# A change to a kernel

A Trainium2 kernel in raw Bass. Each change is traced through the code before it is run; then its result is given, and at the end why.

## The inputs

From the reference program:

~~~python
kernel_name = 'mk_gnn_preln_d4_gnn_r32_43f6e4'
~~~

The reference program's inputs, by name, type and shape:

~~~text
x: float32 [1250, 128]
src: int32 [21250]
dst: int32 [21250]
edge_attr_16: float32 [21250, 16]
edge_weight1: float32 [21250, 1]
L0_gnn_batch_num: int32 [8]
L0_gnn_W1: float32 [128, 128]
L0_gnn_W2: float32 [128, 128]
L0_gnn_Wo: float32 [128, 128]
L0_gnn_Wn: float32 [128, 128]
L0_gnn_gamma: float32 [128]
L0_gnn_beta: float32 [128]
L1_gnn_W_w: float32 [128, 128]
L1_gnn_W_b: float32 [128]
L1_gnn_a_w: float32 [4, 64]
L1_gnn_a_b: float32 [4]
L2_gnn_weights: float32 [5, 128, 256]
L2_gnn_atts: float32 [5, 2, 256]
L2_gnn_biases: float32 [5, 128]
L2_gnn_edge_ws: float32 [5, 256, 16]
L2_gnn_edge_bs: float32 [5, 256]
L3_gnn_W_in: float32 [128, 128]
L3_gnn_b_in: float32 [128]
L3_gnn_W1: float32 [128, 256]
L3_gnn_b1: float32 [256]
L3_gnn_W2: float32 [256, 128]
L3_gnn_b2: float32 [128]
L3_gnn_clearance: float32 [1]
~~~

## The kernel

This version passes the check below. Parts that the changes do not touch are left out, as marked.

~~~python
from contextlib import ExitStack
import concourse.bass as bass
from concourse import mybir
F32 = mybir.dt.float32
BF16 = mybir.dt.bfloat16
F16 = mybir.dt.float16
I32 = mybir.dt.int32
ALU = mybir.AluOpType
ACT = mybir.ActivationFunctionType
AX_X = mybir.AxisListType.X
P = 128
BIG = 1.0e30
NA = 17
# ... lines 14 to 19 stand in the diff
    def __init__(self, eng, done, start=0):
        self.eng, self.done, self.start, self.n = eng, done, start, 0
    def step(self, ins):
        self.n += 1
        ins.then_inc(self.done, 1)
        self.eng.wait_ge(self.done, self.start + self.n)
class Lot:
    def __init__(self, area):
        self.area, self.at = area, 0
    def take(self, shape, dt=F32):
        n = 1
        for k in shape[1:]:
            n *= k
        size = mybir.dt.size(dt) * n
        view = self.area[0:shape[0], self.at // 2:(self.at + size) // 2].bitcast(dt)
        self.at += -(-size // 32) * 32
        assert self.at <= 2 * self.area.shape[1]
        names = "abcd"[:len(shape) - 1]
        return view.rearrange(f"p ({' '.join(names)}) -> p {' '.join(names)}", **dict(zip(names, shape[1:])))
class Graph:
    pass
class Stage:
# ... lines 42 to 44 left out
    def sem(self, name):
        self.used += 1
        return self.held.enter_context(self.nc.semaphore(name, num=self.first + self.used - 1))
# ... lines 48 to 55 left out
def graph_kernel(nc, a, out):
    N, D = a["x"].shape
    E = a["src"].shape[0]
    T = -(-N // P)
    LAST = N - (T - 1) * P
    NP = T * P
    EA = E + N
    UP = 125
    UE, UN = E // UP, N // UP
    UC = UE + UN
    assert UP * UE == E and UP * UN == N and UC % 10 == 0
    USED = (EA + T * (P - 1)) // P
    CH = -(-USED // RING) * RING
    G = 2
    GC = 96
    NCH = G * GC
# ... lines 72 to 77 left out
    AT = H2 * NA
    ATT0 = 5 * 512
    table = nc.dram_tensor("node_rows", [NP, HF2], F32).ap()
    table1 = nc.dram_tensor("node_rows_narrow", [NP, D], F32).ap()
    sorted_d = nc.dram_tensor("sorted_edges", [NCH * P, REC], F32).ap()
    ctx = ExitStack()
    with ctx:
        def sb(name, shape, dt=F32):
            return ctx.enter_context(nc.sbuf_tensor(name, shape, dt))
        ps = ctx.enter_context(nc.psum_tensor("ps", [P, 4096], F32))
        lane = sb("lane", [P, P])
        lane16 = sb("lane16", [P, P], BF16)
        part = sb("part", [P, 1])
        ident = sb("ident", [P, P])
        ident16 = sb("ident16", [P, P], F16)
        identb = sb("identb", [P, P], BF16)
# ... lines 94 to 97 left out
        tens = sb("tens", [P, 10])
        nodeid = sb("nodeid", [P, NP], F16)
        chunkid = sb("chunkid", [P, NCH])
        x = sb("x_sb", [P, T, D])
        h = sb("h_sb", [P, T, D])
        hT = sb("hT", [P, NP])
        wide = sb("wide", [P, T, HF2])
# ... lines 105 to 112 stand in the diff
        ring = sb("ring", [P, RING, HF2])
        slot_idx = sb("slot_idx", [P, RING], I32)
        scratch = sb("scratch", [P, 3600])
        carry_in = sb("carry_in", [4, 2, NCH])
# ... lines 117 to 119 left out
        logits = sb("logits", [P, NCH, 4])
        attr_part = sb("attr_part", [P, NCH, L * H2])
        w0 = logits[:].rearrange("p c h -> p (c h)")[:, 0:4 * D].rearrange("p (n d) -> p n d", n=4)
# ... lines 123 to 130 left out
        cols = sb("cols", [P, 8])
        g = Graph()
        g.nc, g.a, g.out, g.N, g.D, g.T = nc, a, out, N, D, T
        g.LAST, g.NP, g.E, g.EA, g.UP, g.UE = LAST, NP, E, EA, UP, UE
        g.UN, g.UC, g.CH, g.G, g.GC, g.NCH = UN, UC, CH, G, GC, NCH
        g.H1, g.F1, g.H2, g.F2, g.L, g.HF2 = H1, F1, H2, F2, L, HF2
        g.HID, g.STEPS, g.DT, g.AT, g.ATT0, g.table = HID, STEPS, DT, AT, ATT0, table
# ... lines 138 to 145 stand in the diff
        g.chunk_rows = sorted_d.rearrange("(c p) k -> p c k", p=P)
        g.got = [ctx.enter_context(nc.semaphore(f"gathered{k}")) for k in range(RING)]
        g.put = [ctx.enter_context(nc.semaphore(f"scattered{k}")) for k in range(2)]
        g.gathered = 0
        g.stage = Stage(nc)
        g.sem = g.stage.sem
        g.scan_a, g.scan_b = h[:].rearrange("p t d -> p (t d)"), hT[:]
# ... lines 153 to 164 left out
def constants(g):
    nc = g.nc
    made, split, xin = g.sem("const_made"), g.sem("const_dve"), g.sem("x_loaded")
    T, LAST, NP = g.T, g.LAST, g.NP
    with nc.Block(name="constants") as block:
        @block.gpsimd
        def _(pool):
            pool.iota(g.lane[:], [[1, P]], base=1, channel_multiplier=0, allow_small_or_imprecise_dtypes=True)
            pool.iota(g.lane16[:], [[1, P]], base=1, channel_multiplier=0, allow_small_or_imprecise_dtypes=True)
            pool.iota(g.part[:], [[0, 1]], base=1, channel_multiplier=1, allow_small_or_imprecise_dtypes=True)
            pool.iota(g.tens[:], [[1, T]], base=0, channel_multiplier=0, allow_small_or_imprecise_dtypes=True)
            pool.iota(g.nodeid[:], [[1, NP]], base=0, channel_multiplier=0, allow_small_or_imprecise_dtypes=True)
# ... lines 177 to 179 left out
        def _(dve):
            dve.memset(g.x[:, T - 1, :], 0.0).then_inc(split, 1)
# ... lines 182 to 184 left out
            for out, op in ((g.ident, ALU.is_equal), (g.ident16, ALU.is_equal), (g.identb, ALU.is_equal),
                            (g.upper, ALU.is_gt), (g.lower, ALU.is_lt)):
                dve.tensor_scalar(out[:], g.lane[:], g.part[:, 0:1], None, op)
        @block.sync
        def _(sp):
            sp.dma_start(g.x[:, 0:T - 1, :], g.a["x"][0:(T - 1) * P, :].rearrange("(t p) d -> p t d", p=P)).then_inc(xin, 16)
            sp.wait_ge(split, 1)
            sp.dma_start(g.x[0:LAST, T - 1, :], g.a["x"][(T - 1) * P:, :]).then_inc(xin, 16)
            sp.wait_ge(xin, 32)
def sort_edges(g):
    nc, a = g.nc, g.a
    UP, UC, UE, UN, T, NCH = g.UP, g.UC, g.UE, g.UN, g.T, g.NCH
    B = 5
    PAIRS = UC // (2 * B)
    rec, scr = g.rec, g.scratch
    s_in, s_self, s_dve = g.sem("sort_in"), g.sem("sort_self"), g.sem("sort_dve")
    s_hot, s_tr, s_ev = g.sem("sort_onehot"), g.sem("sort_transposed"), g.sem("sort_evacuated")
    s_cnt, s_base, s_look, s_rank = g.sem("sort_counted"), g.sem("sort_base"), g.sem("sort_looked"), g.sem("sort_ranked")
    s_zero, s_pos = g.sem("sort_zeroed"), g.sem("sort_positions")
# ... lines 204 to 210 stand in the diff
        digits_i = sb("digits_i", [P, 4, UC], I32)
        attr_in = sb("attr_in", [P, UE, 16])
        w_in = sb("w_in", [P, UE])
        dst16 = sb("dst16", [P, UC], F16)
        dstf = sb("dstf", [P, UC])
        dhi = sb("dhi", [P, UC, T], BF16)
        hot = sb("hot", [P, 2, B, P], BF16)
        before = sb("before", [P, UC, 2, T], BF16)
        rank = sb("rank", [P, UC])
        eqs = sb("eqs", [P, 2, B, P], BF16)
        pos = sb("pos", [P, UC], I32)
        posf = sb("posf", [P, UC])
        stage = sb("stage", [P, 2, RING, REC])
        stage_i = sb("stage_i", [P, 2, RING], I32)
        nch = sb("nch", [P, 6, T])
        nch_i = sb("nch_i", [P, T], I32)
        tilef = sb("tilef", [P, NCH])
        past = sb("past", [P, NCH, T])
        packed = sb("packed", [P, NCH // RING])
# ... lines 230 to 236 stand in the diff
            def _(sp):
                sp.dma_start(ends_i[0:UP, 1, 0:UE], a["dst"].rearrange("(p c) -> p c", c=UE)).then_inc(s_in, 16)
                sp.dma_start(ends_i[0:UP, 0, 0:UE], a["src"].rearrange("(p c) -> p c", c=UE)).then_inc(s_in, 16)
                sp.dma_start(w_in[0:UP, :], a["edge_weight1"].rearrange("(p c) o -> p (c o)", c=UE)).then_inc(s_in, 16)
                sp.dma_start(attr_in[0:UP], a["edge_attr_16"].rearrange("(p c) k -> p c k", c=UE)).then_inc(s_in, 16)
                sp.wait_ge(s_zero, 1)
                sp.dma_start(g.sorted_d.rearrange("(p c) k -> p (c k)", p=P),
                             rec[:].rearrange("p c k -> p (c k)")).then_inc(s_zero, 16)
                sp.wait_ge(s_zero, 17)
            @block.gpsimd
            def _(pool):
                for side in range(2):
                    last = pool.iota(ends_i[0:UP, side, UE:UC], [[1, UN]], base=0, channel_multiplier=UN)
                last.then_inc(s_self, 1)
                with pool.Fori(0, UC // (2 * RING)) as i:
                    for u in range(2):
                        pool.wait_ge(s_zero, 17)
                        pool.wait_ge(s_stage, 2 * i + u + 1)
                        pool.sem_inc(s_round, 1)
# ... lines 256 to 258 left out
                for u in range(2):
                    pool.wait_ge(s_put[u], 16 * RING * (UC // (2 * RING)))
            @block.vector
            def _(dve):
                c = Chain(dve, s_dve)
                dve.memset(rec[:], 0.0).then_inc(s_zero, 1)
                dve.wait_ge(s_in, 64)
                dve.wait_ge(s_self, 1)
                for side in range(2):
                    dve.tensor_scalar(digits_i[0:UP, 2 * side, :], ends_i[0:UP, side, :], 7, None, ALU.arith_shift_right)
                    last = dve.tensor_scalar(digits_i[0:UP, 2 * side + 1, :], ends_i[0:UP, side, :], P - 1, None, ALU.bitwise_and)
# ... lines 270 to 282 left out
                with dve.Fori(0, PAIRS) as i:
                    for u in range(2):
                        dve.wait_ge(s_cnt, 2 * i + u + 1)
                        dve.tensor_tensor(hot[0:UP, u], g.lane16[0:UP, :].unsqueeze(1).broadcast_to([UP, B, P]),
                                          rec[0:UP, bass.ds((2 * i + u) * B, B), R_DLO].unsqueeze(2).broadcast_to([UP, B, P]),
                                          ALU.is_equal).then_inc(s_hot, 1)
                dve.wait_ge(s_ev, 2 + 2 * PAIRS)
                for t in range(T):
                    last = dve.tensor_tensor_scan(cum[:, :, t], g.ones[:, 0:1].broadcast_to([P, UC]), cnt[:, :, t],
                                                  0.0, ALU.mult, ALU.add)
                last.then_inc(s_base, 1)
# ... lines 294 to 304 left out
                dve.tensor_tensor(before[:, :, 1], cum, before[:, :, 0], ALU.subtract).then_inc(s_base, 1)
# ... lines 306 to 332 left out
            def _(pe):
                pe.sem_inc(s_cnt, 2)
                pe.wait_ge(s_dve, 1)
                with pe.Fori(0, PAIRS) as i:
                    for u in range(2):
                        pe.wait_ge(s_hot, 2 * i + u + 1)
                        pe.wait_ge(s_ev, 2 * i + u + 1)
                        turned = bank[2 + u].bitcast(BF16)
                        for k in range(B):
                            pe.transpose(turned[:, k * P:k * P + UP], hot[0:UP, u, k, :], g.identb[0:UP, 0:UP])
                        for k in range(B):
                            mm = pe.matmul(bank[4 + u][:, k * T:(k + 1) * T], hot[0:UP, u, k, :],
                                           dhi[0:UP, bass.ds((2 * i + u) * B + k, 1), :].rearrange("p o t -> p (o t)"), start=True, stop=True)
                        mm.then_inc(s_cnt, 1)
                pe.wait_ge(s_base, 1)
                pe.wait_ge(s_ev, 2 + 2 * PAIRS)
                pe.matmul(bank[0][:, 0:T], g.upper[:], cum[:, UC - 1, :], start=True, stop=True)
                pe.matmul(bank[1][:, 0:T], g.ones[:], cum[:, UC - 1, :], start=True, stop=True).then_inc(s_look, 1)
                pe.sem_inc(s_rank, 2)
                pe.wait_ge(s_dst16, 1)
                pe.wait_ge(s_base, 2)
                with pe.Fori(0, PAIRS) as i:
                    for u in range(2):
                        pe.wait_ge(s_rank, 2 * i + u + 1)
                        for k in range(B):
# ... lines 358 to 361 left out
                            mm = pe.matmul(bank[2 + 3 * u + k // 4][0:UP, (k % 4) * P:(k % 4) * P + UP],
                                           dst16[0:UP, bass.ds(col, 1)].broadcast_to([UP, UP]), g.ident16[0:UP, 0:UP],
                                           start=True, stop=True)
                        mm.then_inc(s_look, 1)
            @block.scalar
            def _(act):
                act.sem_inc(s_ev, 2)
                act.wait_ge(s_in, 64)
                act.wait_ge(s_self, 1)
                act.copy(dst16[0:UP, :], ends_i[0:UP, 1, :]).then_inc(s_dst16, 1)
                with act.Fori(0, PAIRS) as i:
                    for u in range(2):
                        act.wait_ge(s_cnt, 2 * i + u + 3)
                        turned = bank[2 + u].bitcast(BF16)[:, 0:B * P].rearrange("p (c e) -> p c e", e=P)
                        act.copy(hotT[:, bass.ds((2 * i + u) * B, B), 0:UP], turned[:, :, 0:UP])
                        act.copy(cnt[:, bass.ds((2 * i + u) * B, B), :],
                                 bank[4 + u][:, 0:B * T].rearrange("p (c t) -> p c t", t=T)).then_inc(s_ev, 1)
                act.wait_ge(s_pos, 1)
                for u in range(2):
                    act.copy(stage_i[0:UP, u, :], pos[0:UP, u * RING:(u + 1) * RING])
                    act.copy(stage[0:UP, u], rec[0:UP, u * RING:(u + 1) * RING, :]).then_inc(s_stage, 1)
                with act.Fori(1, UC // (2 * RING)) as i:
                    for u in range(2):
                        act.wait_ge(s_put[u], 16 * RING * i)
                        act.copy(stage_i[0:UP, u, :], pos[0:UP, bass.ds((2 * i + u) * RING, RING)])
                        act.copy(stage[0:UP, u], rec[0:UP, bass.ds((2 * i + u) * RING, RING), :]).then_inc(s_stage, 1)
            weights(g, block, s_pos)
def sorted_views(g):
# ... lines 390 to 402 stand in the diff
    inner = lot.take([P, G, 4])
    near = lot.take([P, 2, NCH])
    with nc.Block(name="views") as block:
        @block.sync
        def _(sp):
            sp.dma_start(rec[:], g.chunk_rows).then_inc(s_rec, 16)
            sp.wait_ge(s_rec, 16)
        @block.vector
        def _(dve):
            c = Chain(dve, s_dve)
            dve.tensor_scalar(ends[:, 0, :], g.part[:, 0:1].broadcast_to([P, 4]), 1.0, None, ALU.is_equal)
            dve.tensor_scalar(ends[:, 1, :], g.part[:, 0:1].broadcast_to([P, 4]), float(P), None, ALU.is_equal)
            dve.wait_ge(s_rec, 16)
            dve.tensor_copy(g.idx[:, 0, :], rec[:, :, R_SRC])
# ... lines 417 to 436 stand in the diff
            fwd, bwd = g.reset[:, 0, 0], g.reset[:, 1, 0]
            for way, own, nxt, edge in ((fwd, slice(1, P), slice(0, P - 1), 0), (bwd, slice(0, P - 1), slice(1, P), P - 1)):
                dve.tensor_tensor(way[:, :, own], dstrow[0:GC, :, own], dstrow[0:GC, :, nxt], ALU.not_equal)
                last = dve.memset(way[:, :, edge:edge + 1], 1.0)
            c.step(last)
            for way in (fwd, bwd):
                last = dve.tensor_scalar(way, way, -BIG, None, ALU.mult)
            c.step(last)
# ... lines 445 to 447 left out
            for k in range(4):
                last = dve.tensor_reduce(inner[0:GC, :, k], fwd[:, :, 1:P], AX_X, ALU.min)
            last.then_inc(s_inner, 1)
# ... lines 451 to 454 left out
            for at in (slice(1, NCH), slice(0, NCH - 1)):
                last = dve.tensor_tensor(g.carry_in[:, 0 if at.start else 1, at], near[0:4, 0, 1:NCH], near[0:4, 1, 0:NCH - 1],
                                         ALU.not_equal)
            c.step(last)
# ... lines 459 to 463 left out
        def _(pe):
            pe.sem_inc(s_tr, 2)
            pe.wait_ge(s_dst, 1)
            for n in range(G):
                pe.transpose(bank[6][0:GC, n * P:(n + 1) * P], dstf[:, n * GC:(n + 1) * GC], g.ident[:]).then_inc(s_rows, 1) \
                    if n == G - 1 else pe.transpose(bank[6][0:GC, n * P:(n + 1) * P], dstf[:, n * GC:(n + 1) * GC], g.ident[:])
            for side in range(2):
                mm = pe.matmul(bank[7][0:4, side * NCH:(side + 1) * NCH], ends[:, side, :], dstf, start=True, stop=True)
            mm.then_inc(s_near, 1)
            with pe.Fori(0, BATCHES) as i:
# ... lines 474 to 483 stand in the diff
                tr = pe.transpose(bank[5][0:4, n * GC:(n + 1) * GC], inner[0:GC, n, :], g.ident[0:GC, 0:GC])
            tr.then_inc(s_carry, 1)
        @block.scalar
        def _(act):
            act.sem_inc(s_ev, 2)
# ... lines 489 to 498 stand in the diff
    bank = [g.ps[:, 512 * k:512 * k + 512] for k in range(8)]
    lot = Lot(g.scratch[:].bitcast(BF16))
    att = lot.take([P, L * H2 * 2 * F2])
# ... lines 502 to 504 left out
    rows = lot.take([P, P])
    NR = 2 * L * H2 + 4
    count = lot.take([P, 1], I32)
    prod = g.wide[:].rearrange("p t f -> p (t f)")
    LOADS = 19
    @block.sync
    def _(sp):
# ... lines 512 to 520 left out
        load(g.cols[:, 5:6], a["L3_gnn_clearance"].partition_broadcast(P))
        sp.wait_ge(free, 1)
        load(ewn[:, :, :, 0:NA - 1], a["L2_gnn_edge_ws"].rearrange("l (h f) k -> f l h k", h=H2))
        load(rows[0:L * H2, :], a["L2_gnn_edge_bs"].rearrange("l (h f) -> (l h) f", h=H2))
        load(rows[L * H2:2 * L * H2, :], a["L2_gnn_atts"].rearrange("l h f -> (l h) f")[:, F2:])
# ... lines 526 to 533 left out
    def _(dve):
# ... lines 535 to 539 left out
        for src, folded, vec in ((g.w1x, g.w1x, a1), (g.bias1, g.bias1, a1)):
# ... lines 541 to 546 left out
        for l in range(L):
            for side in range(2):
                at = (l * 2 + side) % 4 * HF2
                part = prod[:, at:at + HF2].rearrange("p (h f) -> p h f", h=H2)
# ... lines 551 to 563 left out
    def _(pe):
        pe.wait_ge(s_in, 16 * LOADS)
        pe.transpose(bank[3][:, 0:NR], rows[0:NR, :], g.ident[0:NR, 0:NR]).then_inc(s_col, 1)
        pe.wait_ge(s_ewn, 1)
        for l in range(L):
            tr = pe.transpose(bank[l // 4][0:AT, (l % 4) * D:(l % 4) * D + D],
                              ewn[:, l].rearrange("p h k -> p (h k)"), g.ident[:])
        tr.then_inc(s_turn, 1)
        for l in range(L):
            for hd in range(H2):
                mm = pe.matmul(bank[2][0:NA, l * H2 + hd:l * H2 + hd + 1], ewn[:, l, hd, :], attj[:, l, hd:hd + 1],
                               start=True, stop=True)
        mm.then_inc(s_v, 1)
def attribute_logits(g):
    nc, L, H2, NCH = g.nc, g.L, g.H2, g.NCH
    q = {n: g.sem(f"attr_{n}") for n in ("weights", "staged", "turned", "copied", "products", "taken")}
    bank = [g.ps[:, 512 * k:512 * k + 512] for k in range(8)]
    B, ROWS = 4, 32
    PAIRS = NCH // (2 * B)
    lot = Lot(g.scratch[:].bitcast(BF16))
# ... lines 584 to 597 left out
            def take(n, u):
                dve.wait_ge(q["products"], n + 1)
                dve.tensor_copy(g.attr_part[:, bass.ds(n * B, B), :],
                                bank[6 + u][:, 0:B * L * H2].rearrange("p (c q) -> p c q", c=B)).then_inc(q["taken"], 1)
# ... lines 602 to 638 left out
    nc, T, D = g.nc, g.T, g.D
# ... lines 640 to 664 left out
def turn_nodes(g, pe, turned, banks=0):
    for t in range(g.T):
        tr = pe.transpose(g.ps[:, 512 * banks + t * P:512 * banks + (t + 1) * P], g.h[:, t, :], g.ident[:])
        if t % 4 == 3 or t == g.T - 1:
            tr.then_inc(turned, 1)
def turn_copies(g, act, turned, banks=0, start=0):
# ... lines 671 to 673 left out
        last = act.copy(g.hT[:, at:to], g.ps[:, 512 * banks + at:512 * banks + to])
# ... lines 675 to 677 left out
def pool_gathers(pool, g, rows, width, staged, free, round_, got, ready=None):
    H = RING // 2
# ... lines 680 to 687 left out
def block0(g):
    nc, T, D, N, NP, CH = g.nc, g.T, g.D, g.N, g.NP, g.CH
    bank = [g.ps[:, 512 * k:512 * k + 512] for k in range(8)]
    flat = g.wide[:].rearrange("p t f -> p (t f)")
    l1T, h2T = flat[:, 0:NP], flat[:, NP:2 * NP]
    H = RING // 2
# ... lines 694 to 730 left out
    got, before = g.got, g.gathered
    g.gathered += 16 * (CH // RING)
    s_hi, s_mid, s_rest, s_lo, s_sum = (g.sem(f"b0_{n}") for n in ("hi", "mid", "rest", "lo", "summed"))
    lot = Lot(g.scratch[:].bitcast(BF16))
    parts = lot.take([P, 3, 3, D], BF16)
    rest = lot.take([P, 3, D])
    hot = lot.take([P, 3, NP], BF16)
    with nc.Block(name="b0_edges") as block:
# ... lines 739 to 769 left out
        def _(pe):
# ... lines 771 to 773 left out
            with pe.Fori(0, CH // RING) as i:
                for k in range(RING):
                    c, m = i * RING + k, k % 3
                    pe.wait_ge(s_lo, c + 1)
                    pe.sem_inc(free, 1)
                    for part in range(3):
                        for n, (p, q) in enumerate(halves(g)):
                            mm = pe.matmul(bank[n][:, 0:q - p], parts[:, m, part, :], hot[:, m, p:q],
                                           start=False, stop=True, skip_group_check=True)
                    mm.then_inc(s_sum, 1)
    s_xn, s_out, s_dve, s_sq, s_std, s_norm, s_turn = (g.sem(f"b0_{n}") for n in
                                                       ("xn", "out", "dve", "var", "std", "normed", "turned"))
    s_sc2 = g.sem("b0_xn_scaled")
    lot = Lot(g.scratch[:].bitcast(BF16))
    xnT, oT, sq = lot.take([P, NP]), lot.take([P, NP]), l1T
    k = lot.take([P, 8])
    with nc.Block(name="b0_finish") as block:
# ... lines 791 to 797 left out
        def _(pe):
# ... lines 799 to 803 left out
            for t in range(T):
                w = P if t < T - 1 else g.LAST
                tr = pe.transpose(bank[t // 4][0:w, (t % 4) * D:(t % 4) * D + D], oT[:, t * P:t * P + w], g.ident[:])
                if t % 4 == 3 or t == T - 1:
                    tr.then_inc(s_turn, 1)
        @block.vector
        def _(dve):
# ... lines 811 to 817 left out
            for n, (p, q) in enumerate(halves(g)):
                dve.wait_ge(s_out, n + 1)
                last = dve.tensor_copy(oT[:, p:q], bank[3 + n][:, 0:q - p])
# ... lines 821 to 830 left out
            c.step(dve.tensor_tensor(k[:, 3:4], k[:, 3:4], g.cols[:, 0:1], ALU.mult))
            dve.tensor_scalar(oT[:, 0:N], oT[:, 0:N], k[:, 3:4], g.cols[:, 1:2], ALU.mult, ALU.add).then_inc(s_norm, 1)
            add_nodes(g, dve, bank, s_turn)
def add_nodes(g, dve, bank, turned):
    for t in range(0, g.T, 4):
        dve.wait_ge(turned, t // 4 + 1)
# ... lines 837 to 844 left out
def round_tiles(g, i):
    assert g.T <= 15 and 4 * RING <= 24
    _, packed = g.nc.values_load_multi_w_load_instructions(g.round_tiles[0:1, bass.ds(i, 1)], engines=[mybir.EngineType.PE],
                                                           min_val=ALL_ONE, max_val=g.T * ALL_ONE)
    return packed[0]
def tile_of(packed, k):
    return (packed >> (4 * k)) & 15 if k else packed & 15
# ... lines 852 to 875 stand in the diff
    ends = lot.take([P, 2, G, H])
    rowbuf = lot.take([4, 4, NCH])
    F0, M0 = g.scan_a[0:GC, 0:HG * P], g.scan_b[0:GC, 0:HG * P]
    lg = g.logits
    rows = bank[0:4]
# ... lines 881 to 890 stand in the diff
            with pe.Fori(0, GROUPS // 2) as i:
                for u in range(2):
# ... lines 893 to 903 stand in the diff
                tr = pe.transpose(bank[b // 4][0:GC, (b % 4) * P:(b % 4) * P + P], lg[:, (b % G) * GC:(b % G + 1) * GC, b // G], g.ident[:])
            tr.then_inc(q["edge_rows"], 1)
            for way, (scan, row_, carry, back) in enumerate(((q["scan0"], q["row0"], q["carry0"], q["carry0_turned"]),
                                                             (q["scan1"], q["row1"], q["carry1"], q["carry1_turned"]))):
                pe.wait_ge(scan, 1)
                for n in range(G):
                    tr = pe.transpose(bank[2 + way][0:H, n * GC:(n + 1) * GC], ends[0:GC, way, n, :], g.ident[0:GC, 0:GC])
                tr.then_inc(row_, 1)
                pe.wait_ge(carry, 1)
                for n in range(G):
                    tr = pe.transpose(bank[6 + way][0:GC, n * H:(n + 1) * H], rowbuf[0:H, 2 * way + 1, n * GC:(n + 1) * GC],
                                      g.ident[0:H, 0:H])
                tr.then_inc(back, 1)
            pe.wait_ge(q["maxima"], 1)
            for b in range(HG):
                tr = pe.transpose(bank[4 + b // 4][:, (b % 4) * GC:(b % 4 + 1) * GC], M0[:, b * P:(b + 1) * P], g.ident[0:GC, 0:GC])
            tr.then_inc(q["max_turned"], 1)
# ... lines 921 to 923 left out
            pe.sem_inc(q["summed"], 3)
            with pe.Fori(0, CH // RING) as i:
                packed = round_tiles(g, i) - ALL_ONE
                for k in range(RING):
# ... lines 928 to 931 left out
                    pe.sem_inc(q["free"], 1)
                    pe.matmul(g.ps[:, bass.ds(t * HF, HF)], hot[:, m, :], msg[:, m, 0:HF], start=False, stop=True,
                              skip_group_check=True)
                    pe.matmul(g.ps[:, bass.ds(t * EX + g.ATT0, EX)], hot[:, m, :], msg[:, m, HF:HF + EX], start=False, stop=True,
                              skip_group_check=True).then_inc(q["summed"], 1)
# ... lines 937 to 960 stand in the diff
                    dve.wait_ge(q["looked"], 2 * i + u + 1)
# ... lines 962 to 968 stand in the diff
                    dve.wait_ge(q["masked"], 2 * i + u + 3)
                    dve.tensor_reduce(lg[:, chunks, 0:H], masked[:, u, :].rearrange("p (c h w) -> p c h w", c=CB, h=H),
                                      AX_X, ALU.add).then_inc(q["reduced"], 1)
# ... lines 972 to 975 left out
            dve.tensor_tensor(ls, ls, g.unreal[:].unsqueeze(2).broadcast_to([P, NCH, H]), ALU.add).then_inc(q["logits"], 1)
            dve.wait_ge(q["edge_rows"], 1)
# ... lines 978 to 981 left out
            for way, (scan, row_, carry, back) in enumerate(((q["scan0"], q["row0"], q["carry0"], q["carry0_turned"]),
# ... lines 983 to 993 left out
                on = g.carry_on[0:H, way, :]
# ... lines 995 to 1005 left out
                last = sweep()
                if way == 0:
                    c.step(last)
            last.then_inc(q["maxima"], 1)
            dve.wait_ge(q["max_turned"], 1)
            for b in range(HG // 4):
                hs = lg[:, :, 2 * b:2 * b + 2].rearrange("p c h -> p h c")
                last = dve.tensor_tensor(hs, hs, bank[4 + b][:, 0:2 * NCH].rearrange("p (h c) -> p h c", h=2), ALU.subtract)
            last.then_inc(q["shifted"], 1)
            dve.wait_ge(q["weights"], 1)
            with dve.Fori(0, CH // RING) as i:
                for k in range(RING):
# ... lines 1018 to 1022 left out
                    if extra == "attributes":
# ... lines 1024 to 1027 left out
                        dve.tensor_scalar(msg[:, m, F:HF], g.ring[:, k, F:HF], lg[:, one, 1], None, ALU.mult).then_inc(q["dve_msg"], 1)
                    else:
                        dve.wait_ge(got[k], before + 16 * (i + 1))
                        dve.tensor_tensor(msg[:, m, 0:HF].rearrange("p (h f) -> p h f", h=H),
                                          g.ring[:, k, 0:HF].rearrange("p (h f) -> p h f", h=H),
                                          wt.unsqueeze(2).broadcast_to([P, H, F]), ALU.mult).then_inc(q["dve_msg"], 1)
        @block.scalar
        def _(act):
            for u in range(2):
                act.copy(g.slot_idx[:, u * half:(u + 1) * half], g.idx[:, 0, u * half:(u + 1) * half]).then_inc(q["staged"], 1)
# ... lines 1038 to 1063 left out
def block1(g):
    nc, T, D, H, F = g.nc, g.T, g.D, g.H1, g.F1
    attention(g, "b1", H, F, g.w1x[:], g.bias1, g.table1, g.ab1[:].unsqueeze(1).broadcast_to([P, g.NCH, H]), "weights")
    s_dve = g.sem("b1_finish")
# ... lines 1068 to 1078 left out
def block2(g):
    nc, T, D, L, H, F, AT = g.nc, g.T, g.D, g.L, g.H2, g.F2, g.AT
    HF = H * F
    bank = [g.ps[:, 512 * k:512 * k + 512] for k in range(8)]
    with nc.Fori(0, L) as l:
# ... lines 1084 to 1086 left out
        q = {n: g.sem(f"b2_finish_{n}") for n in names}
        lot = Lot(g.scratch[:].bitcast(BF16))
# ... lines 1089 to 1091 left out
        with nc.Block(name="b2_finish") as block:
            @block.vector
            def _(dve):
# ... lines 1095 to 1099 left out
                dve.tensor_tensor(att.rearrange("p t (h k) -> p t h k", h=H), sums,
                                  den.unsqueeze(3).broadcast_to([P, T, H, NA]), ALU.mult).then_inc(q["attr"], 1)
# ... lines 1102 to 1104 left out
                dve.sem_inc(q["read"], 1)
# ... lines 1106 to 1111 left out
            def _(pe):
                pe.wait_ge(q["attr"], 1)
                for t in range(T):
# ... lines 1115 to 1117 left out
                    tr = pe.transpose(bank[b][0:AT, (t % 4) * P:(t % 4) * P + P], att[:, t, :], g.ident[:])
                    if t % 4 == 3 or t == T - 1:
                        tr.then_inc(q["attr_turned"], 1)
                pe.wait_ge(q["attr_copied"], 3)
                pe.wait_ge(q["read"], 1)
                for t in range(T):
                    mm = pe.matmul(g.ps[:, t * D:(t + 1) * D], attT[:, t * P:(t + 1) * P],
                                   g.ew[:, bass.ds(l, 1), :].rearrange("p o d -> p (o d)"), start=True, stop=True)
                mm.then_inc(q["attr_sum"], 1)
                pe.wait_ge(q["h"], 1)
                turn_nodes(g, pe, q["turned"], banks=4)
            @block.scalar
            def _(act):
                for n in range(3):
                    act.wait_ge(q["attr_turned"], n + 1)
                    w = min(4, T - 4 * n) * P
                    act.copy(attT[:, n * 512:n * 512 + w], bank[6 + n % 2][0:AT, 0:w]).then_inc(q["attr_copied"], 1)
                turn_copies(g, act, q["turned"], banks=4)
        g.stage.clear()
    with nc.Block(name="b2_add") as block:
        @block.vector
        def _(dve):
            dve.tensor_tensor(g.x[:], g.x[:], g.h[:], ALU.add)
# ... lines 1141 to 1147 stand in the diff
    b_in, b2 = lot.take([P, D]), lot.take([P, D])
    keep = lot.take([P, 1])
    deg, rdeg = lot.take([P, T]), lot.take([P, T])
    aggT = lot.take([P, NP])
    tmp = lot.take([P, T, D])
    hot_d = lot.take([P, RING, P], BF16)
    lots = [Lot(g.scratch[:].bitcast(BF16)), Lot(g.wide[:].rearrange("p t f -> p (t f)").bitcast(BF16))]
    hot_s = [lots[k % 2].take([P, NP], BF16) for k in range(RING)]
    zT = g.wide[:].rearrange("p t f -> p (t f)").rearrange("p (k n) -> p k n", k=2)
    REGION = 4 * 512
    assert REGION == 1 << 11
    names = ("loaded", "hots", "summed", "taken", "dve", "degrees", "apart", "divided", "turned", "rows_back", "cols_back")
    q = {n: g.sem(f"b3_{n}") for n in names}
    assert T % 2 == 0
    with nc.Block(name="b3_counts") as block:
# ... lines 1163 to 1169 left out
        def _(dve):
            c = Chain(dve, q["dve"])
            c.step(dve.tensor_scalar(keep, g.cols[:, 5:6], 0.0, None, ALU.max))
            c.step(dve.tensor_scalar(keep, keep, -DT, 1.0, ALU.mult, ALU.add))
            with dve.Fori(0, CH // RING) as i:
                for k in range(RING):
# ... lines 1176 to 1180 left out
                    dve.tensor_scalar(hot_s[k], g.nodeid[:], g.rec[:, one, R_SRC], None, ALU.is_equal).then_inc(q["hots"], 1)
# ... lines 1182 to 1186 left out
            for t in range(T - 2, 0, -2):
                dve.tensor_tensor(C[:, t:t + 2, :], C[:, t:t + 2, :], C[:, t - 2:t, :], ALU.subtract).then_inc(q["apart"], 1)
                dve.wait_ge(q["apart"], (T - t) // 2)
            for t in range(T - 1):
                dve.wait_ge(q["turned"], 2 * t + 2)
                dve.tensor_copy(C[:, t, (t + 1) * P:NP], g.ps[:, REGION:REGION + (T - 1 - t) * P]).then_inc(q["cols_back"], 1)
        @block.tensor
        def _(pe):
            pe.sem_inc(q["summed"], RING)
            pe.sem_inc(q["taken"], 2)
            for b in range(8):
                pe.matmul(bank[b], g.zerob[:, 0:P], g.zerob[:], start=True, stop=True, skip_group_check=True)
            with pe.Fori(0, CH // RING) as i:
                packed = round_tiles(g, i)
                for k in range(RING):
# ... lines 1202 to 1205 left out
                    for p, e in halves(g):
                        mm = pe.matmul(g.ps[:, bass.ds(region + p, e - p)], hot_d[:, k, :], hot_s[k][:, p:e],
                                       start=False, stop=True, skip_group_check=True)
                    mm.then_inc(q["summed"], 1)
            pe.wait_ge(q["divided"], T)
            for t in range(T):
                if t:
                    pe.wait_ge(q["rows_back"], t)
                for s_ in range(t, T):
                    tr = pe.transpose(g.ps[:, (s_ - t) * P:(s_ - t + 1) * P], C[:, t, s_ * P:(s_ + 1) * P], g.ident[:])
                tr.then_inc(q["turned"], 1)
                if t < T - 1:
                    if t:
                        pe.wait_ge(q["cols_back"], t)
                    for s_ in range(t + 1, T):
                        tr = pe.transpose(g.ps[:, REGION + (s_ - t - 1) * P:REGION + (s_ - t) * P], C[:, s_, t * P:(t + 1) * P], g.ident[:])
                    tr.then_inc(q["turned"], 1)
# ... lines 1223 to 1243 left out
    with nc.Block(name="b3_steps") as block:
        @block.tensor
        def _(pe):
            for n, (p, e) in enumerate(parts):
                for t in range(p // P, e // P):
                    mm = pe.matmul(bank[5 + n][:, t * P - p:t * P - p + P], g.hT[:, t * P:(t + 1) * P], w_in, start=True, stop=True)
                mm.then_inc(q["start"], 1)
            def gather(i, n):
                p, e = parts[n]
                for s_ in range(T):
                    if n == 0 and s_ % 4 == 0:
                        pe.wait_ge(q["h"], 3 * i + s_ // 4 + 1)
                    mm = pe.matmul(bank[n][:, 0:e - p], g.h[:, s_, :], C[:, s_, p:e], start=s_ == 0, stop=s_ == T - 1)
# ... lines 1257 to 1288 left out
            def copy(i, n):
                p, e = parts[n]
                act.wait_ge(q["agg"], 3 * i + n + 1)
                act.copy(aggT[:, p:e], bank[n][:, 0:e - p]).then_inc(q["aggT"], 1)
# ... lines 1293 to 1361 left out
~~~

## The check

Each version is built for the chip and then run in the instruction-level simulator with its race detector on. The run must end, and the outputs must be finite and agree with the reference within bounds. A version can fail by a data race, a semaphore race, a deadlock, NaN or inf, wrong values, a read of memory that it has not written, or a refusal by the build. The simulator fills memory that was never written with NaN and refuses most reads of bytes that still belong to an earlier tile. The race detector takes semaphore waits and drains, with what follows from them, as order. Queue order serves between TensorE's matmuls and transposes, except in the row-tile case below; on another engine it does not order a compute instruction's write after an earlier compute instruction's read, whatever the distance. It also counts as data races, when nothing orders them, two engines on one PSUM bank and 32-partition quadrant, reads included; two matmuls from different row tiles of one tiling mode into one bank and quadrant; and two Pool instructions in which different Q7 cores both read or both write the same 16 partitions, the cores being counted from each operand's start partition. A wait on an engine's compute instruction covers its earlier compute instructions. Most reads of SBUF or PSUM bytes last written under another tensor's name are refused, padding included.

## Change 1, to the kernel above

~~~diff
--- before.py
+++ after.py
@@ -14,6 +14,7 @@
 REC = 24
 (R_SHI, R_SLO, R_DHI, R_DLO, R_W, R_ORIG, R_SRC, R_ATTR) = range(8)
 R_REAL = R_ATTR + NA - 1
+HALF = 64
 RING = 6
 ALL_ONE = (16 ** RING - 1) // 15
 class Chain:
@@ -105,8 +106,10 @@
         small = sb("small", [P, T, 8])
         stat = sb("stat", [P, 4, T])
         rec = sb("rec", [P, NCH, REC])
-        onehotT = sb("onehotT", [P, 2, NCH * P], BF16)
-        himask = sb("himask", [P, NCH, 2, T], BF16)
+        arena = sb("arena", [P, 2, NCH * P], BF16)
+        onehotT = arena[:, 0, :]
+        NB = NP // HALF
+        blockmask = arena[:, 1, 0:NCH * 2 * NB].rearrange("p (c s b) -> p c s b", s=2, b=NB)
         idx = sb("idx", [P, 2, NCH], I32)
         round_tiles = sb("round_tiles", [P, NCH // RING], I32)
         tile_end = sb("tile_end", [P, T], I32)
@@ -138,8 +141,8 @@
         g.table1, g.sorted_d, g.ps, g.lane, g.lane16, g.part = table1, sorted_d, ps, lane, lane16, part
         g.ident, g.ident16, g.identb, g.upper, g.lower, g.ones = ident, ident16, identb, upper, lower, ones
         g.zerob, g.tens, g.nodeid, g.chunkid, g.x, g.h = zerob, tens, nodeid, chunkid, x, h
-        g.hT, g.wide, g.small, g.stat, g.rec, g.onehotT = hT, wide, small, stat, rec, onehotT
-        g.himask, g.idx, g.round_tiles, g.tile_end, g.ring, g.slot_idx, g.scratch = himask, idx, round_tiles, tile_end, ring, slot_idx, scratch
+        g.hT, g.wide, g.small, g.stat, g.rec, g.arena, g.onehotT = hT, wide, small, stat, rec, arena, onehotT
+        g.blockmask, g.idx, g.round_tiles, g.tile_end, g.ring, g.slot_idx, g.scratch = blockmask, idx, round_tiles, tile_end, ring, slot_idx, scratch
         g.carry_in, g.carry_on, g.reset, g.unreal, g.logits, g.attr_part = carry_in, carry_on, reset, unreal, logits, attr_part
         g.w0, g.w1x, g.w2x, g.ew, g.attr_vec, g.bias1, g.ab1 = w0, w1x, w2x, ew, attr_vec, bias1, ab1
         g.bias2, g.floor2, g.cols = bias2, floor2, cols
@@ -204,7 +207,7 @@
     s_put = g.put
     s_stage, s_round, s_dst16 = g.sem("sort_staged"), g.sem("sort_put_round"), g.sem("sort_dst16")
     if True:
-        lot = Lot(g.onehotT[:, 1, :])
+        lot = Lot(g.arena[:, 1, :])
         def sb(name, shape, dt=F32):
             return lot.take(shape, dt)
         ends_i = sb("ends_i", [P, 2, UC], I32)
@@ -230,7 +233,7 @@
         cnt = scr[:, 0:UC * T].rearrange("p (c t) -> p c t", t=T)
         cum = scr[:, UC * T:2 * UC * T].rearrange("p (c t) -> p c t", t=T)
         picked = scr[:, 0:2 * UC * T].rearrange("p (c s t) -> p c s t", s=2, t=T)
-        hotT = g.onehotT[:, 0, 0:UC * P].rearrange("p (c e) -> p c e", e=P)
+        hotT = g.arena[:, 0, 0:UC * P].rearrange("p (c e) -> p c e", e=P)
         bank = [g.ps[:, 512 * k:512 * k + 512] for k in range(8)]
         with nc.Block(name="sort") as block:
             @block.sync
@@ -390,13 +393,16 @@
     nc = g.nc
     P_, T, NCH, GC, G = P, g.T, g.NCH, g.GC, g.G
     rec = g.rec
-    B = 3
+    B = 4
+    NB = g.NP // HALF
     BATCHES = NCH // (2 * B)
     s_rec, s_dve, s_hot, s_tr, s_ev = (g.sem(f"view_{n}") for n in ("records", "dve", "onehot", "turned", "copied"))
     s_dst, s_rows, s_near, s_inner, s_carry = (g.sem(f"view_{n}") for n in ("dst", "dst_rows", "first_last", "inner", "carry"))
     bank = [g.ps[:, 512 * k:512 * k + 512] for k in range(8)]
     lot = Lot(g.scratch[:].bitcast(BF16))
-    hot = lot.take([P, 2, 2, B, P], BF16)
+    hot = lot.take([P, 2, B, 2, HALF], BF16)
+    digits_i = lot.take([P, 2, 2, NCH], I32)
+    digits = lot.take([P, 2, NCH, 2])
     dstf = lot.take([P, NCH])
     ends = lot.take([P, 2, 4])
     dstrow = lot.take([P, G, P])
@@ -417,20 +423,23 @@
             dve.tensor_scalar(g.unreal[:], rec[:, :, R_REAL], -1.0, BIG, ALU.add, ALU.mult)
             dve.scalar_tensor_tensor(dstf, rec[:, :, R_DHI], float(P), rec[:, :, R_DLO], ALU.mult, ALU.add).then_inc(s_dst, 1)
             dve.wait_ge(s_dst, 1)
-            dve.tensor_scalar(g.idx[:, 1, :], dstf, -1.0, 0.0, ALU.add, ALU.max)
-            for side, field in ((0, R_DHI), (1, R_SHI)):
-                dve.tensor_tensor(g.himask[:, :, side, :], g.tens[:].unsqueeze(1).broadcast_to([P, NCH, T]),
-                                  rec[:, :, field].unsqueeze(2).broadcast_to([P, NCH, T]), ALU.is_equal)
+            c.step(dve.tensor_scalar(g.idx[:, 1, :], dstf, -1.0, 0.0, ALU.add, ALU.max))
+            for side in range(2):
+                dve.tensor_scalar(digits_i[:, 0, side, :], g.idx[:, 1 - side, :], HALF - 1, None, ALU.bitwise_and)
+                last = dve.tensor_scalar(digits_i[:, 1, side, :], g.idx[:, 1 - side, :], 6, None, ALU.arith_shift_right)
+            c.step(last)
+            for side in range(2):
+                dve.tensor_copy(digits[:, 0, :, side], digits_i[:, 0, side, :])
+                last = dve.tensor_copy(digits[:, 1, :, side], digits_i[:, 1, side, :])
+            c.step(last)
+            dve.tensor_tensor(g.blockmask[:], g.nodeid[:, 0:NB].unsqueeze(1).unsqueeze(1).broadcast_to([P, NCH, 2, NB]),
+                              digits[:, 1].unsqueeze(3).broadcast_to([P, NCH, 2, NB]), ALU.is_equal)
             with dve.Fori(0, BATCHES) as i:
                 for u in range(2):
                     dve.wait_ge(s_tr, 2 * i + u + 1)
-                    chunks = bass.ds((2 * i + u) * B, B)
-                    dve.tensor_tensor(hot[:, u, 0], g.lane16[:].unsqueeze(1).broadcast_to([P, B, P]),
-                                      rec[:, chunks, R_DLO].unsqueeze(2).broadcast_to([P, B, P]), ALU.is_equal)
-                    for k in range(B):
-                        last = dve.tensor_scalar(hot[:, u, 1, k, :], g.nodeid[:, 0:P], rec[:, bass.ds((2 * i + u) * B + k, 1), R_SLO],
-                                                 None, ALU.is_equal)
-                    last.then_inc(s_hot, 1)
+                    dve.tensor_tensor(hot[:, u], g.nodeid[:, 0:HALF].unsqueeze(1).unsqueeze(1).broadcast_to([P, B, 2, HALF]),
+                                      digits[:, 0, bass.ds((2 * i + u) * B, B), :].unsqueeze(3).broadcast_to([P, B, 2, HALF]),
+                                      ALU.is_equal).then_inc(s_hot, 1)
             dve.wait_ge(s_rows, 1)
             rows = bank[6][0:GC, 0:G * P].rearrange("p (g e) -> p g e", g=G)
             c.step(dve.tensor_copy(dstrow[0:GC], rows))
@@ -474,10 +483,9 @@
                 for u in range(2):
                     pe.wait_ge(s_hot, 2 * i + u + 1)
                     pe.wait_ge(s_ev, 2 * i + u + 1)
-                    for side in range(2):
-                        turned = bank[2 * u + side].bitcast(BF16)
-                        for k in range(B):
-                            tr = pe.transpose(turned[:, k * P:(k + 1) * P], hot[:, u, side, k, :], g.identb[:])
+                    turned = bank[u].bitcast(BF16)
+                    for k in range(B):
+                        tr = pe.transpose(turned[:, k * P:(k + 1) * P], hot[:, u, k].rearrange("p s e -> p (s e)"), g.identb[:])
                     tr.then_inc(s_tr, 1)
             pe.wait_ge(s_inner, 1)
             for n in range(G):
@@ -489,10 +497,7 @@
             with act.Fori(0, BATCHES) as i:
                 for u in range(2):
                     act.wait_ge(s_tr, 2 * i + u + 3)
-                    for side in range(2):
-                        last = act.copy(g.onehotT[:, side, bass.ds((2 * i + u) * B * P, B * P)],
-                                        bank[2 * u + side].bitcast(BF16)[:, 0:B * P])
-                    last.then_inc(s_ev, 1)
+                    act.copy(g.onehotT[:, bass.ds((2 * i + u) * B * P, B * P)], bank[u].bitcast(BF16)[:, 0:B * P]).then_inc(s_ev, 1)
 def weights(g, block, free):
     a, D, L, H1, F1, H2, F2, HF2, AT = g.a, g.D, g.L, g.H1, g.F1, g.H2, g.F2, g.HF2, g.AT
     s_in, s_dve, s_ewn, s_turn, s_v, s_col = (g.sem(f"wts_{n}") for n in ("loaded", "dve", "edge", "turned", "v", "columns"))
@@ -852,24 +857,25 @@
 def attention(g, name, H, F, weights_, bias, table, logit_terms, extra, layer=0, layers=1):
     nc, T, D, NCH, CH, G, GC = g.nc, g.T, g.D, g.NCH, g.CH, g.G, g.GC
     HF, S = H * F, 2 * H
-    CB = 24 // H
-    W20 = 2 * T
-    WIDTH = CB * H * W20
+    NB = g.NP // HALF
+    CB = 12 // H
+    WIDTH = CB * H * 2 * NB
     GROUPS = NCH // CB
     assert GROUPS % 2 == 0
     HG = H * G
     EX = g.AT if extra == "attributes" else H
     half = RING // 2
     bank = [g.ps[:, 512 * k:512 * k + 512] for k in range(8)]
-    names = ("rows", "rows_copied", "rows_read", "stored", "dve", "split", "looked", "masked", "logits", "edge_rows",
+    names = ("folded", "scores", "rows", "rows_copied", "stored", "dve", "split", "looked", "masked", "logits", "edge_rows",
              "scan0", "row0", "carry0", "carry0_turned", "scan1", "row1", "carry1", "carry1_turned", "maxima", "max_turned",
              "shifted", "weights", "staged", "free", "round", "act_msg", "dve_msg", "summed", "reduced")
     q = {n: g.sem(f"{name}_{n}") for n in names}
     got, before = g.got, g.gathered + 16 * (CH // RING) * layer
     g.gathered += 16 * (CH // RING) * layers
     lot = Lot(g.scratch[:].bitcast(BF16))
-    scores = lot.take([P, 2, 3, H, T], BF16)
-    rest = lot.take([P, 2, S, T])
+    scores = lot.take([P, 3, H, 2, NB], BF16)
+    folded = lot.take([P, S])
+    left = lot.take([P, 3, NB, S])
     msg = lot.take([P, 3, HF + EX])
     hot = lot.take([P, 3, P])
     masked = lot.take([P, 2, WIDTH])
@@ -881,10 +887,16 @@
     with nc.Block(name=name) as block:
         @block.tensor
         def _(pe):
+            pe.wait_ge(q["folded"], 1)
+            for b in range(NB):
+                for on in (0, HALF):
+                    mm = pe.matmul(bank[6][on:on + HALF, b * S:(b + 1) * S], g.hT[:, b * HALF:(b + 1) * HALF],
+                                   folded, start=True, stop=True)
+            mm.then_inc(q["scores"], 1)
             for t in range(T):
                 if t >= 4:
-                    pe.wait_ge(q["rows_read"], t - 3)
-                pe.matmul(rows[t % 4][:, 0:HF + S], g.hT[:, t * P:(t + 1) * P], weights_, start=True, stop=True).then_inc(q["rows"], 1)
+                    pe.wait_ge(q["rows_copied"], t - 3)
+                pe.matmul(rows[t % 4][:, 0:HF], g.hT[:, t * P:(t + 1) * P], weights_[:, 0:HF], start=True, stop=True).then_inc(q["rows"], 1)
             pe.sem_inc(q["masked"], 2)
             pe.sem_inc(q["reduced"], 2)
             pe.wait_ge(q["split"], 1)
@@ -893,11 +905,9 @@
                     pe.wait_ge(q["masked"], 2 * i + u + 1)
                     for k in range(CB):
                         c = (2 * i + u) * CB + k
-                        out = bank[4 + u][:, k * H * W20:(k + 1) * H * W20].rearrange("p (h s t) -> p h s t", h=H, s=2)
-                        for side in range(2):
-                            for part in range(3):
-                                mm = pe.matmul(out[:, :, side, :], g.onehotT[:, side, bass.ds(c * P, P)], scores[:, side, part],
-                                               start=part == 0, stop=part == 2)
+                        for part in range(3):
+                            mm = pe.matmul(bank[4 + u][:, k * H * 2 * NB:(k + 1) * H * 2 * NB], g.onehotT[:, bass.ds(c * P, P)],
+                                           scores[:, part].rearrange("p h s b -> p (h s b)"), start=part == 0, stop=part == 2)
                     mm.then_inc(q["looked"], 1)
             pe.wait_ge(q["logits"], 1)
             for b in range(HG):
@@ -937,24 +947,32 @@
         @block.vector
         def _(dve):
             c = Chain(dve, q["dve"])
-            small = g.small[:, :, 0:S]
+            dve.tensor_copy(folded, weights_[:, HF:HF + S]).then_inc(q["folded"], 1)
+            c.step(dve.memset(scores, 0.0))
+            dve.wait_ge(q["scores"], 1)
+            found = bank[6][:, 0:NB * S].rearrange("p (b s) -> p b s", b=NB)
+            if bias is not None:
+                last = dve.tensor_tensor(left[:, 0], found, bias[:, HF:HF + S].unsqueeze(1).broadcast_to([P, NB, S]), ALU.add)
+            else:
+                last = dve.tensor_copy(left[:, 0], found)
+            c.step(last)
+            ends_of = ((slice(0, HALF), 0, slice(0, H)), (slice(HALF, P), 1, slice(H, S)))
+            for n in range(3):
+                for on, side, cols in ends_of:
+                    last = dve.tensor_copy(scores[on, n, :, side, :].rearrange("p h b -> p b h"), left[on, n, :, cols])
+                if n < 2:
+                    c.step(last)
+                    for on, side, cols in ends_of:
+                        last = dve.tensor_tensor(left[on, n + 1, :, cols], left[on, n, :, cols],
+                                                 scores[on, n, :, side, :].rearrange("p h b -> p b h"), ALU.subtract)
+                    c.step(last)
+            last.then_inc(q["split"], 1)
             for t in range(T):
                 dve.wait_ge(q["rows"], t + 1)
                 if bias is not None:
                     dve.tensor_tensor(g.wide[:, t, 0:HF], rows[t % 4][:, 0:HF], bias[:, 0:HF], ALU.add).then_inc(q["rows_copied"], 1)
-                    last = dve.tensor_tensor(small[:, t, :], rows[t % 4][:, HF:HF + S], bias[:, HF:HF + S], ALU.add)
                 else:
                     dve.tensor_copy(g.wide[:, t, 0:HF], rows[t % 4][:, 0:HF]).then_inc(q["rows_copied"], 1)
-                    last = dve.tensor_copy(small[:, t, :], rows[t % 4][:, HF:HF + S])
-                last.then_inc(q["rows_read"], 1)
-            dve.wait_ge(q["rows_read"], T)
-            part = [scores[:, :, n] for n in range(3)]
-            src4 = small.rearrange("p t (s h) -> p s h t", s=2)
-            rest4 = [rest[:, n].rearrange("p (s h) t -> p s h t", s=2) for n in range(2)]
-            c.step(dve.tensor_copy(part[0], src4))
-            c.step(dve.tensor_tensor(rest4[0], src4, part[0], ALU.subtract))
-            c.step(dve.tensor_copy(part[1], rest4[0]))
-            dve.tensor_tensor(part[2], rest4[0], part[1], ALU.subtract).then_inc(q["split"], 1)
             with dve.Fori(0, GROUPS // 2) as i:
                 for u in range(2):
                     chunks = bass.ds((2 * i + u) * CB, CB)
@@ -962,7 +980,7 @@
                     dve.wait_ge(q["reduced"], 2 * i + u + 1)
                     dve.tensor_tensor(masked[:, u, :].rearrange("p (c h w) -> p c h w", c=CB, h=H),
                                       bank[4 + u][:, 0:WIDTH].rearrange("p (c h w) -> p c h w", c=CB, h=H),
-                                      g.himask[:, chunks].rearrange("p c s t -> p c (s t)").unsqueeze(2).broadcast_to([P, CB, H, W20]),
+                                      g.blockmask[:, chunks].rearrange("p c s b -> p c (s b)").unsqueeze(2).broadcast_to([P, CB, H, 2 * NB]),
                                       ALU.mult).then_inc(q["masked"], 1)
                 for u in range(2):
                     chunks = bass.ds((2 * i + u) * CB, CB)
@@ -1141,7 +1159,7 @@
 def block3(g):
     nc, a, T, D, NP, CH, HID, DT = g.nc, g.a, g.T, g.D, g.NP, g.CH, g.HID, g.DT
     bank = [g.ps[:, 512 * k:512 * k + 512] for k in range(8)]
-    flat = g.onehotT[:].rearrange("p s e -> p (s e)")
+    flat = g.arena[:].rearrange("p s e -> p (s e)")
     C = flat[:, 0:2 * T * NP].bitcast(F32).rearrange("p (t n) -> p t n", t=T)
     lot = Lot(flat[:, 2 * T * NP:])
     w_in, w1, w2 = lot.take([P, D]), lot.take([P, HID]), lot.take([P, 2, D])
~~~

### Trace

1. The hunks in order.
   - Constants: `HALF = 64`.
   - Allocation: `arena` [P,2,NCH*P] bf16 replaces `onehotT`. `onehotT` becomes its plane 0, `blockmask` lies in plane 1, and `himask` goes.
   - `g` fields: renamed to match.
   - Sort: `Lot` and `hotT` now name `arena`.
   - Views: `B` 3→4; `hot`, `digits_i`, `digits`; new mask and one-hot; one transpose per chunk in banks 0 and 1; one ACT copy.
   - Attention: `CB = 12 // H`; semaphores `folded` and `scores` come, `rows_read` goes; `scores`, `folded`, `left` in scratch; score matmuls into bank 6; split by partition halves; one lookup product per part.
   - block3: `flat` from `arena`.

2. Sizes. `tens` is [P,10] and takes an iota of T, so T=10, NP=1280 and NB=20. NCH is 192. Each arena plane has 24576 elements. `blockmask` needs 192·2·20=7680, which fits. Later shapes rest on H2=2, F2=128 (`lg[:, one, 1]` with `msg[:, m, F:HF]`) and H1=4, F1=32 (four logits per chunk).

3. Who else owns plane 1? The sort's `Lot(g.arena[:, 1, :])` fills it, and block3's `C` overwrites it. The mask is written in the block "views" after the block "sort", and its visible readers are the attentions. `C` covers plane 0 too and always destroyed the one-hots those same attentions read. All of these go under the one name `arena`, so no byte is read under a foreign name. Lines left out that might use the plane cannot be judged.

4. Views scratch, in bytes: hot 2·4·2·64·2=2048; digits_i 3072; digits 3072; dstf 768; ends 32; dstrow 1024; inner 32; near 1536. The total is 11584 against 14400. It fits.

5. Are the digits right? `g.idx[:, 0, :]` takes R_SRC, which block3 compares with the zero-based `nodeid`. `dstf` is DHI·128+DLO with DLO compared to a one-based lane, so `idx[:, 1, :]` = max(dstf−1,0) is the zero-based dst. With `g.idx[:, 1 - side, :]`, side 0 is dst and side 1 is src, the order of the old mask (`(0, R_DHI), (1, R_SHI)`). A node 1000 gives 1000&63=40 and 1000>>6=15, and 15·64+40=1000. The int32 bitwise and shift operations have the same form as those in the sort.
   A padding record now selects dst node 0, where DLO=0 formerly matched nothing. Does a wrong logit result? `g.unreal` is (0−1)·1e30 there and is added to the logits, so the finite score disappears. Closed.

6. Order in the views Vector stream. `idx[:, 0]` is written before the instruction that increments `s_dst`, and `dve.wait_ge(s_dst, 1)` covers it. `idx[:, 1]` is stepped, `digits_i` is stepped, `digits` is stepped. Each step waits on the last of a pair, which covers the earlier instructions. The mask and one-hot operands have three free dimensions, the number the old masked product already used. All start at partition 0, so the quadrant hang of the Vector engine does not arise. `nodeid` in fp16 holds 0..63 exactly.

7. One-hot loop: BATCHES=192/8=24. PE and ACT each preload 2 into `s_tr` and `s_ev`.
   - i=0,u=0: DVE waits s_tr≥1, passes and raises `s_hot` to 1. PE needs s_hot 1 and s_ev 1, writes bank 0 and raises s_tr to 3. ACT waits 3, copies and raises s_ev to 3.
   - i=1,u=0: DVE waits s_tr≥3, meaning the first transposes are done with hot slot 0. PE waits s_ev≥3, meaning bank 0 has been copied.
   - i=12,u=1: DVE needs 26, which is batch 23's end (2+24), the previous user of slot 1.
   - i=23,u=1: the columns start at 47·512=24064 and end at 24576, exactly the plane.

   Four 128-column bf16 transposes take 1024 bytes of a bank. Each count is even and each start 4-byte aligned, so the paired writes of narrow transposes land properly, as the Trainium skill's PSUM page requires. Banks 5 to 7 serve the other products there, so no bank is shared.
   After the transpose, partitions 0..63 hold the dst low digit and 64..127 the src low digit.

8. Attention scratch, in bytes.
   - b1 (H=4, S=8, HF=128, EX=4): scores 3·4·2·20·2=960; folded 32; left 3·20·8·4=1920; msg 1584, padded to 1600; hot 1536; masked 3840; ends 64; rowbuf 3072. The total is 13024.
   - b2 (H=2, S=4, HF=256, EX=34): 480+32+960+3488+1536+3840+32+3072=13440.

   Both are below 14400. WIDTH is 12·40=480 of 512 columns. GROUPS is 64 or 32, both even.

9. Score matmuls. DVE writes `folded` and increments `q["folded"]`; PE waits for 1. For each b, hT[:, b·64:(b+1)·64] gives M=64 and K=128, with output at partitions 0 and 64 of bank 6, columns b·S. Is an output at partition 64 legal? The Trainium skill's TensorE page takes the column tile from the output's start partition, with 0/32/64/96 allowed. Can the pair collide? They have different column tiles and the same row range, hence no cross-row-tile hazard. All use `start=True, stop=True`; a clear of `has_written` bits leaves data untouched and nothing accumulates. The last b=19 ends at column 160. Every partition of these columns is written.

10. Bank 6 reader. DVE waits `q["scores"]`≥1, raised by the last matmul, which covers the earlier ones. PE meanwhile writes banks 0..3, then 4 and 5 after `split`. Bank 6's next visible write is the way-0 carry transpose after `q["carry0"]`, long past the DVE read. No collision follows.

11. Split. `memset(scores, 0.0)` is stepped before the halves are written. For n=0 both copies are made and stepped, both subtractions into left[1] are made and stepped. n=1 does the same for left[2]. At n=2 the second copy increments `split`, covering the first. Inputs and outputs of each half start at 0 together or at 64 together. `cols` 0:H goes to side 0 and H:S to side 1, matching the old "p t (s h)". The copies leave the off-side halves unwritten, but the memset wrote them.

12. Lookup. out[e, h, s, b] sums 128 rows. For s=0 the upper 64 rows contribute zero, leaving the dst score at b·64+low; for s=1 the lower 64 do. The rearranged `(h s b)` agrees with the mask's `(s b)` and with w=40 in the reduction. Three bf16 parts accumulate with start at 0 and stop at 2. The next k clears bits only after the previous group has closed. The `looked`, `masked` and `reduced` counts keep their form; only the trip count changes, to 32 or 16.

13. Removed `rows_read`. PE at t=4 waits rows_copied≥1, t=7 waits 4, t=9 waits 6. `rows_copied` rises once per tile on the only remaining reader of that bank, so the overwrite is ordered. Can PE and DVE block each other? DVE raises `folded` before waiting for `scores`; PE needs only `folded` to produce them, then issues tiles 0..3. DVE finishes the split and drains them. No cycle.
   The list of names grows from 29 to 30 semaphores. `Stage`'s capacity is left out.

14. Forecast: no visible fault. The riskiest new access is the pair of score matmuls into partitions 0 and 64 of bank 6 with the DVE read after; `dve.wait_ge(q["scores"], 1)` closes it, and `c.step(dve.memset(scores, 0.0))` closes the off-side halves. What remains is unseen use of removed names and the semaphore capacity. A pass is expected.

Verdict before the run: it passes the check (chance of passing: 86 in 100).

### Result

The version passed the check.

## Why change 1 passed

A near version failed with a data race:

~~~text
RaceCondition: Single-core race (core 0)
READ(idx) without proper synchronization with prior op WRITE(idx) which is DVE instruction #353, but this READ is only synchronized with DVE instructions through #352.
Prior Instruction I-1132 : DVE TensorScalarPtr wait:S[view_dst]>=1 out=[dt.int32@idx_set+192:[[384, 128], [1, 192]]] in=[dt.float32@scratch_set+2048:[[3600, 128], [1, 192]], -1, 0] op0=AluOpType.add reverse0=False op1=AluOpType.max reverse1=False apply_transpose=False is_tensor_scalar_addr=False is_scalar_tensor_tensor=False is_tensor_tensor_scan=False negate_second_output=False 
[cut]
~~~

From that version to this one:

~~~diff
--- before.py
+++ after.py
@@ -399,5 +399,4 @@
     s_rec, s_dve, s_hot, s_tr, s_ev = (g.sem(f"view_{n}") for n in ("records", "dve", "onehot", "turned", "copied"))
     s_dst, s_rows, s_near, s_inner, s_carry = (g.sem(f"view_{n}") for n in ("dst", "dst_rows", "first_last", "inner", "carry"))
-    s_digits = g.sem("view_row_numbers")
     bank = [g.ps[:, 512 * k:512 * k + 512] for k in range(8)]
     lot = Lot(g.scratch[:].bitcast(BF16))
@@ -425,7 +424,5 @@
             dve.scalar_tensor_tensor(dstf, rec[:, :, R_DHI], float(P), rec[:, :, R_DLO], ALU.mult, ALU.add).then_inc(s_dst, 1)
             dve.wait_ge(s_dst, 1)
-            dve.tensor_scalar(g.idx[:, 1, :], dstf, -1.0, 0.0, ALU.add, ALU.max)
-            dve.sem_inc(s_digits, 1)
-            dve.wait_ge(s_digits, 1)
+            c.step(dve.tensor_scalar(g.idx[:, 1, :], dstf, -1.0, 0.0, ALU.add, ALU.max))
             for side in range(2):
                 dve.tensor_scalar(digits_i[:, 0, side, :], g.idx[:, 1 - side, :], HALF - 1, None, ALU.bitwise_and)
~~~

The place most easily broken is the new read of `g.idx[:, 1, :]` on the engine that has just written it. Before the change that row was written in this stretch and no nearby Vector instruction read it; now `digits_i` for side 0 is computed from it at once.

The passing version wraps the write in `c.step(...)`. `Chain.step` attaches `ins.then_inc(self.done, 1)` to the instruction itself and then waits, so the increment fires on completion of the write.

The near version used `dve.sem_inc(s_digits, 1)` followed by `dve.wait_ge(s_digits, 1)`. The message says the write is DVE instruction #353 while the READ of `idx` is synchronized only through #352: the free-standing increment did not cover the write before it. The printed writer, with `in=[dt.float32@scratch_set+2048...` and operands -1 and 0, is the `tensor_scalar` on `dstf`. The reader is cut off; likely it is the `bitwise_and` for side 0.

The deciding rule comes from the PSUM page: a sequencer-only increment waits for dispatch, not completion, and the increment belongs on the producing instruction. The Vector page adds that the automatic DRAIN after each Vector instruction does not make a same-engine read after write safe. On a chip the near version could read stale indices; not run.

The trace in hindsight. The forecast was right. Step 6 decided it: "`idx[:, 1]` is stepped, `digits_i` is stepped, `digits` is stepped". Its first item names the ordering which the near version lacked, though without saying why an attached increment differs from a free-standing one.

One statement is inexact. Step 3 says that block3's `C` overwrites plane 1, but `C` has 2·10·1280=25600 elements and reaches only the first 1024 of that plane; block3's `lot` starts behind it there. The conclusion of step 3 does not depend on this. Recounted: the views scratch is 11584 bytes, the attention scratch 13024 and 13440 against 14400, and the names go from 29 to 30.

Step 8 takes H1=4 and F1=32 from step 2's inference, since the lines that set them are left out. The pass settles the open doubts of step 14 as far as this build and simulator go: no removed name is missed, and the semaphores suffice.

To carry over. When a change makes an engine read bytes its own previous instruction wrote, check that the semaphore increment is attached to the writing instruction or to a later compute instruction of that engine, or that an explicit drain stands between; a separate `sem_inc` followed by a wait, with no wait or drain between the write and the `sem_inc`, does not signal that write's completion.
